# A change to a kernel

A Trainium2 kernel in raw Bass. Each change is traced through the code before it is run; then its result is given, and at the end why.

## The inputs

From the reference program:

~~~python
kernel_name = 'mk_seq_preln_d1_jaxref_r4_6bef95'
~~~

The reference program's inputs, by name, type and shape:

~~~text
L0_attn_x: float32 [16, 512, 256]
L0_attn_Wq: float32 [256, 256]
L0_attn_bq: float32 [256]
L0_attn_Wk: float32 [256, 256]
L0_attn_bk: float32 [256]
L0_attn_Wv: float32 [256, 256]
L0_attn_bv: float32 [256]
L0_attn_Wo: float32 [256, 256]
L0_attn_bo: float32 [256]
L0_attn_J_attn: float32 [16, 16, 16]
L0_attn_lambda_attn: float32 []
L0_ffn_ln_scale: float32 [256]
L0_ffn_ln_bias: float32 [256]
L0_ffn_gate_w: float32 [8, 256]
L0_ffn_Wg: float32 [8, 256, 512]
L0_ffn_Wu: float32 [8, 256, 512]
L0_ffn_Wd: float32 [8, 512, 256]
L0_ffn_sWg: float32 [256, 512]
L0_ffn_sWu: float32 [256, 512]
L0_ffn_sWd: float32 [512, 256]
~~~

## The kernel

This version passes the check below. Parts that the changes do not touch are left out, as marked.

~~~python
import concourse.bass as bass
from concourse import mybir
from contextlib import ExitStack
F32 = mybir.dt.float32
F32R = mybir.dt.float32r
BF16 = mybir.dt.bfloat16
I32 = mybir.dt.int32
ALU = mybir.AluOpType
ACT = mybir.ActivationFunctionType
AX = mybir.AxisListType
P = 128
NB, S, D = 16, 512, 256
H, HD = 16, 16
KT = D // P
TT = S // P
NT = NB * TT
HG = 4
G = H // HG
PG = P // HD
NE, INTER = 8, 512
IT = INTER // P
EPS = 1e-5
MASK = -1e30
NSLOT = 2 * NT + NE - 1
ZR = 3
EARLY = 4
LEAD = 7
STEPS = G * TT
STACK = 3 * 2 * HD
MROW = STACK
LOADS = 16 * 12
PROLOGUE, TAIL = -1, NB
SHARED_FIRST = 9
class Batch:
    def __init__(self, i, off):
        self.i, self.off = i, off
        self.v = off if isinstance(i, int) and i == 0 else i * 2 + off
        self.par = off % 2
        self.fixed = isinstance(i, int)
    def plus(self, k):
        return Batch(self.i, self.off + k)
    def half(self):
        return self.off // 2 if self.fixed else self.i + self.off // 2
    def at_least(self, n):
        return (not self.fixed) or self.off >= n
    def at_most(self, n):
        return (not self.fixed) or self.off <= n
def over_batches(eng, batch):
    batch(Batch(0, PROLOGUE))
    batch(Batch(0, 0))
    with eng.Fori(0, NB // 2 - 2) as i:
        batch(Batch(i, 1))
        batch(Batch(i, 2))
    for last in (NB - 3, NB - 2, NB - 1, TAIL):
        batch(Batch(0, last))
PIECES = [
    (0, 0, "xt", 0, 1), (0, 1, "xt", 1, 1),
# ... lines 58 to 66 stand in the diff
    (10, 0, "ont", 1, -1),
    (11, 0, "out", 0, -1),
    (12, 0, "out", 1, -1),
    (13, 0, "ot", 2, 0), (13, 1, "mt", 0, 1),
    (14, 0, "gt", 0, -1), (14, 1, "gt", 1, -1),
    (15, 1, "lg", 0, -1),
]
PER_BATCH = {"xt": 2, "k": 2, "q": 2, "qj": 2, "v": 2, "mt": G, "ot": G, "ont": 2, "out": 2, "gt": 2, "lg": 1}
def piece_exists(b, rel):
    d = b.plus(rel)
    return d.at_least(0) and d.at_most(NB - 1)
def pieces_at(b, n, place):
    found = []
    for at, (step, pl, kind, j, rel) in enumerate(PIECES):
        if step == n and pl == place and piece_exists(b, rel):
            found.append((kind, j, b.plus(rel), piece_before(b, at)))
    return found
def piece_before(b, at):
    for bb, upto in ((b, at), (b.plus(-1), len(PIECES))):
        if bb.fixed and bb.off < PROLOGUE:
            return None
        for _, _, kind, j, rel in reversed(PIECES[:upto]):
            if piece_exists(bb, rel):
                return kind, j, bb.plus(rel)
    return None
def slot(d, g):
    return HG * (2 * d.par + g if g < 2 else 2 + g)
def build(nc, x, wqT, bq, wkT, bk, wvT, bv, woT, bo, J, lam, lns, lnb, gwT, Wg, Wu, Wd, sWg, sWu, sWd, out):
    x_v = x.rearrange("b (t p) d -> b p t d", p=P)
    k_parts = nc.dram_tensor("k_parts", [2, 2, 2, H, HD, S], F32, kind="Internal").ap()
    q_parts = nc.dram_tensor("q_parts", [2, 2, 2, H, HD, S], F32, kind="Internal").ap()
    x1_d = nc.dram_tensor("x1_d", [NB, P, TT, D], F32, kind="Internal").ap()
    ys_d = nc.dram_tensor("ys_d", [NT, P, D], F32, kind="Internal").ap()
    xs_d = nc.dram_tensor("xs_d", [NSLOT * P, D], F32, kind="Internal").ap()
    yo_d = nc.dram_tensor("yo_d", [NSLOT * P, D], F32, kind="Internal").ap()
    top = ExitStack()
    with top:
        def sbt(ctx, name, shape, dt=F32):
            return ctx.enter_context(nc.sbuf_tensor(name, shape, dt))
        ident = sbt(top, "ident", [P, P])
        ones = sbt(top, "ones", [P, P])
        mv2 = sbt(top, "mv2", [P, NT, 2])
        eps = sbt(top, "eps", [P, 1])
        gws = sbt(top, "gws", [P, KT, NE])
        gwb = sbt(top, "gwb", [P, KT, NE])
        logits = sbt(top, "logits", [P, NT, NE])
        xs_zeroed = top.enter_context(nc.semaphore("xs_zeroed"))
        with ExitStack() as c:
            attention_stage(nc, c, sbt, x_v, wqT, bq, wkT, bk, wvT, bv, woT, bo, J, lam,
                            k_parts, q_parts, x1_d, xs_d, ident, ones, mv2, eps, xs_zeroed,
                            lns, lnb, gwT, gws, gwb, logits)
        with ExitStack() as c:
            moe_stages(nc, c, sbt, gws, gwb, logits, Wg, Wu, Wd, sWg, sWu, sWd, out,
                       x1_d, ys_d, xs_d, yo_d, ident, ones, mv2, eps)
def attention_stage(nc, ctx, sbt, x_v, wqT, bq, wkT, bk, wvT, bv, woT, bo, J, lam,
                    k_parts, q_parts, x1_d, xs_d, ident, ones, mv2, eps, xs_zeroed,
                    lns, lnb, gwT, gws, gwb, logits):
    def sb(name, shape, dt=F32):
        return sbt(ctx, name, shape, dt)
    def sem(name):
        return ctx.enter_context(nc.semaphore(name))
    wq = sb("wq", [P, KT, D])
    wk = sb("wk", [P, KT, D])
    wv = sb("wv", [P, KT, D])
    wo = sb("wo", [P, KT, D])
    bq_c = sb("bq_c", [P, 2])
    bk_c = sb("bk_c", [P, 2])
    bv_b = sb("bv_b", [P, D])
    bo_b = sb("bo_b", [P, D])
    lam_b = sb("lam_b", [P, 1])
    jb = sb("jb", [P, 2, P])
    ident_bf = sb("ident_bf", [P, P], BF16)
    mask_bf = sb("mask_bf", [P, P], BF16)
    mv1 = sb("mv1", [P, NT, 2])
    rstd1 = sb("rstd1", [P, NT])
# ... lines 142 to 147 stand in the diff
        bi = sbt(c1, "ln_bi", [P, KT])
        xs1 = sbt(c1, "xs1", [P, EARLY, TT, D])
        s_w = nc.alloc_semaphore("s_w")
        s_j = nc.alloc_semaphore("s_j")
        s_x = [nc.alloc_semaphore(f"s_x{r}") for r in range(EARLY)]
        s_jz = nc.alloc_semaphore("s_jz")
        s_id0 = nc.alloc_semaphore("s_id0")
        s_id = nc.alloc_semaphore("s_id")
        s_st = nc.alloc_semaphore("s_st")
        s_ag = nc.alloc_semaphore("s_ag")
        s_ep = nc.alloc_semaphore("s_ep")
        s_sq = nc.alloc_semaphore("s_sq")
        block = c1.enter_context(nc.Block())
        @block.sync
        def _(sp):
            for r in range(EARLY):
                sp.dma_start(xs1[:, r], x_v[r]).then_inc(s_x[r], 16)
            sp.wait_ge(s_w, 16 * 16)
            sp.nop(nofuse=True)
            sp.wait_ge(s_j, 16 * H)
            sp.nop(nofuse=True)
        @block.scalar
        def _(act):
            for t, src in ((wq, wqT), (wk, wkT), (wv, wvT), (wo, woT)):
                act.dma_start(t[:], src.rearrange("(k p) n -> p k n", p=P)).then_inc(s_w, 16)
            for g in range(2):
                for t, src in ((bq_c, bq), (bk_c, bk)):
                    act.dma_start(t[:, g:g + 1], src[g * P:(g + 1) * P].rearrange("(p o) -> p o", o=1)).then_inc(s_w, 16)
            act.dma_start(bv_b[:], bv.rearrange("(o n) -> o n", o=1).to_broadcast([P, D])).then_inc(s_w, 16)
            act.dma_start(bo_b[:], bo.rearrange("(o n) -> o n", o=1).to_broadcast([P, D])).then_inc(s_w, 16)
            act.dma_start(lam_b[:], lam.rearrange("(o n) -> o n", o=1).to_broadcast([P, 1])).then_inc(s_w, 16)
            act.dma_start(gw[:], gwT.rearrange("(k p) n -> p k n", p=P)).then_inc(s_w, 16)
            for k in range(KT):
                for t, src in ((sc, lns), (bi, lnb)):
                    act.dma_start(t[:, k:k + 1], src[k * P:(k + 1) * P].rearrange("(p o) -> p o", o=1)).then_inc(s_w, 16)
            act.wait_ge(s_jz, 1)
            for h in range(H):
                r = (h % PG) * HD
                act.dma_start(jb[r:r + HD, h // PG, r:r + HD], J[h]).then_inc(s_j, 16)
            act.wait_ge(s_ep, 1)
            act.wait_ge(s_ag, EARLY * TT)
            nc.scalar.activation(rstd1[:, 0:EARLY * TT], mv1[:, 0:EARLY * TT, 1], ACT.Sqrt, bias=eps[:, 0:1]).then_inc(s_sq, 1)
        @block.gpsimd
        def _(pool):
            nc.gpsimd.memset(jb[:], 0.0).then_inc(s_jz, 1)
            nc.gpsimd.memset(zrows[:], 0.0)
            nc.gpsimd.memset(ident[:], 0.0).then_inc(s_id0, 1)
            nc.gpsimd.memset(ident_bf[:], 0.0).then_inc(s_id0, 1)
            nc.gpsimd.memset(mask_bf[:], 0.0).then_inc(s_id0, 1)
            nc.gpsimd.memset(ones[:], 1.0).then_inc(s_id0, 1)
            pool.wait_ge(s_id0, 4)
            for t in (ident, ident_bf):
                nc.gpsimd.affine_select(out=t[:], in_=t[:], compare_op=ALU.not_equal, fill=1.0, base=0,
# ... lines 201 to 206 stand in the diff
                nc.gpsimd.tensor_scalar(gwb[:, k], gw[:, k], bi[:, k:k + 1], None, ALU.mult)
            pool.wait_ge(s_j, 16 * H)
            nc.gpsimd.tensor_scalar(jb[:], jb[:], lam_b[:, 0:1], None, ALU.mult).then_inc(s_id, 1)
        @block.vector
        def _(dve):
            nc.vector.memset(eps[:], EPS).then_inc(s_ep, 1)
            for r in range(EARLY):
                dve.wait_ge(s_x[r], 16)
                if r >= 2:
                    dve.wait_ge(s_ag, (r - 1) * TT)
                for t in range(TT):
                    nc.vector.bn_stats(st1[:, r % 2, t], xs1[:, r, t]).then_inc(s_st, 1)
                dve.wait_ge(s_st, (r + 1) * TT)
                for t in range(TT):
                    nc.vector.bn_aggr(mv1[:, r * TT + t], st1[:, r % 2, t]).then_inc(s_ag, 1)
# ... lines 222 to 228 stand in the diff
    th = sb("th", [P, 2, S])
    part = {n: sb("part_" + n, [P, 2, S], F32R) for n in ("kh", "kl", "th", "tl")}
    vt = sb("vt", [P, 2, TT, H, 2 * HD])
    probs = sb("probs", [P, 2, HG, S])
    mx = sb("mx", [P, 2, TT, HG])
    nm = sb("nm", [P, TT, P], F32R)
    mT = sb("mT", [P, S], F32R)
    osb = sb("osb", [P, S])
    rec = sb("rec", [P, TT, HG])
    on = sb("on", [P, 2, TT, D])
    onT = sb("onT", [P, KT, S])
    xres = sb("xres", [P, TT, D])
    st2 = sb("st2", [P, TT, 6])
    mvs = sb("mvs", [P, TT, 2])
    pace = sb("pace", [1, 2])
    ps_rows = [ctx.enter_context(nc.psum_tensor(f"ps_rows{r}", [P, S], F32)) for r in range(2)]
    ps_cols = [ctx.enter_context(nc.psum_tensor(f"ps_cols{r}", [P, 2, S], F32)) for r in range(2)]
    ps_o = ctx.enter_context(nc.psum_tensor("ps_o", [P, S], F32))
    ps_m = ctx.enter_context(nc.psum_tensor("ps_m", [P, S], F32))
    rows_ready = sem("rows_ready")
    max_done = sem("max_done")
    nm_ready = sem("nm_ready")
    nmh_ready = sem("nmh_ready")
    mrow_loaded = sem("mrow_loaded")
    cols_ready = sem("cols_ready")
    exp_done = sem("exp_done")
    sel_done = sem("sel_done")
    pv_done = sem("pv_done")
    o_taken = sem("o_taken")
    ready = {k: sem(k + "_ready") for k in PER_BATCH}
    taken = {k: sem(k + "_taken") for k in PER_BATCH}
    x_loaded = sem("x_loaded")
    xn_ready = sem("xn_ready")
    xres_loaded = sem("xres_loaded")
    xres_ready = sem("xres_ready")
    kth_done = sem("kth_done")
    hi_done = sem("hi_done")
    thi_done = sem("thi_done")
    lo_done = sem("lo_done")
    tlo_done = sem("tlo_done")
    lin_out = [sem(f"lin_out{r}") for r in range(2)]
    tan_out = [sem(f"tan_out{r}") for r in range(2)]
    stack01 = [sem(f"stack01_{r}") for r in range(2)]
    stack23 = [sem(f"stack23_{r}") for r in range(2)]
    rec_ready = sem("rec_ready")
    x1_stored = [sem(f"x1_stored{r}") for r in range(2)]
    st2_ready = sem("st2_ready")
    mvs_ready = sem("mvs_ready")
    const_ready = sem("const_ready")
    ring_loaded = [sem(f"ring_loaded{r}") for r in range(4)]
    st1_ready = sem("st1_ready")
    mv1_ready = sem("mv1_ready")
    root1 = sem("root1")
    rstd1_ready = sem("rstd1_ready")
    ring = [probs[:, r // 2, r % 2 * 2:r % 2 * 2 + 2].rearrange("p h s -> p (h s)").rearrange("p (t d) -> p t d", t=TT)
            for r in range(4)]
    def count(kind, j, b):
        return b.v * PER_BATCH[kind] + j + 1
    def unit(b, n):
        m = n + LEAD
        return b.plus(m // STEPS), (m % STEPS) // TT, m % TT
    block = ctx.enter_context(nc.Block())
    @block.tensor
    def _(pe):
        def piece(b, n, place):
            for kind, j, d, before in pieces_at(b, n, place):
                if before:
                    pe.wait_ge(taken[before[0]], count(*before))
                if kind == "xt":
                    pe.wait_ge(xn_ready, d.v + 1)
                    for t in range(TT):
                        mm = nc.tensor.transpose(ps_m[:, t * P:(t + 1) * P], xn[:, t, j * P:(j + 1) * P], ident[:])
                elif kind in ("k", "q"):
                    pe.wait_ge(taken["xt"], count("xt", 1, d))
                    w = wk if kind == "k" else wq
                    for k in range(KT):
                        mm = nc.tensor.matmul(ps_m[:], w[:, k, j * P:(j + 1) * P], xT[:, k], start=k == 0, stop=k == KT - 1)
                elif kind == "qj":
                    pe.wait_ge(kth_done, d.v * 4 + 3 + j)
                    mm = nc.tensor.matmul(ps_m[:], jb[:, j], th[:, j], start=True, stop=True)
                elif kind == "v":
                    for tt in range(2):
                        t = 2 * j + tt
                        for k in range(KT):
                            mm = nc.tensor.matmul(ps_m[:, tt * D:(tt + 1) * D], xT[:, k, t * P:(t + 1) * P], wv[:, k],
                                                  start=k == 0, stop=k == KT - 1)
                elif kind == "mt":
                    pe.wait_ge(nm_ready, d.v * G + j + 1)
                    for t in range(TT):
                        mm = nc.tensor.transpose(ps_m[:, t * P:(t + 1) * P], nm[:, t].bitcast(F32), ident[:])
                elif kind == "ot":
                    pe.wait_ge(o_taken, d.v * G + j + 1)
                    for t in range(TT):
                        mm = nc.tensor.transpose(ps_m[:, t * P:(t + 1) * P], osb[:, t * P:(t + 1) * P], ident[:])
                elif kind == "ont":
                    pe.wait_ge(taken["ot"], count("ot", G - 1, d))
                    for t in range(TT):
                        mm = nc.tensor.transpose(ps_m[:, t * P:(t + 1) * P], on[:, d.par, t, j * P:(j + 1) * P], ident[:])
                elif kind == "out":
                    pe.wait_ge(taken["ont"], count("ont", 1, d))
                    for tt in range(2):
                        t = 2 * j + tt
                        for k in range(KT):
                            mm = nc.tensor.matmul(ps_m[:, tt * D:(tt + 1) * D], onT[:, k, t * P:(t + 1) * P], wo[:, k],
                                                  start=k == 0, stop=k == KT - 1)
                elif kind == "gt":
                    pe.wait_ge(taken["out"], count("out", 1, d))
                    for t in range(TT):
                        mm = nc.tensor.transpose(ps_m[:, t * P:(t + 1) * P], xres[:, t, j * P:(j + 1) * P], ident[:])
                elif kind == "lg":
                    pe.wait_ge(taken["gt"], count("gt", 1, d))
                    for t in range(TT):
                        for k in range(KT):
                            mm = nc.tensor.matmul(ps_m[:, t * NE:(t + 1) * NE], onT[:, k, t * P:(t + 1) * P], gws[:, k],
                                                  start=k == 0, stop=k == KT - 1)
                mm.then_inc(ready[kind], 1)
        def rows(b, n, h):
            d, g, it = unit(b, n)
            if not (d.at_least(0) and d.at_most(NB - 1)):
                return
            first = d.fixed and d.off == 0 and g == 0 and it == 0 and h < 2
            if g != 1 and it == 0 and h == 0:
                if g == 0:
                    pe.wait_ge(stack01[d.par], (d.half() + 1) * LOADS)
                else:
                    pe.wait_ge(stack23[g - 2], (d.v + 1) * LOADS)
            if not first:
                pe.wait_ge(max_done, d.v * (STEPS * HG) + (g * TT + it) * HG + h - 1)
            hh = slot(d, g) + h
            bank = ps_rows[h % 2]
            nc.tensor.matmul(bank[:, 0:(it + 1) * P], qs[0:STACK, hh, it * P:(it + 1) * P],
                             ks[0:STACK, hh, 0:(it + 1) * P], start=True, stop=False)
            nc.tensor.matmul(bank[:, it * P:(it + 1) * P], ident_bf[:], mask_bf[:], start=False, stop=True)\
                .then_inc(rows_ready, 1)
        def cols(b, n, pair):
            g, jt = n // TT, n % TT
            if pair == 0 and jt == 0:
                pe.wait_ge(mrow_loaded, (b.v * G + g + 1) * 16 * HG)
            if not (b.fixed and b.off == 0 and n == 0):
                pe.wait_ge(exp_done, (b.v * STEPS + n) * 2 + pair - 1)
            for e in range(2):
                hh = slot(b, g) + 2 * pair + e
                mm = nc.tensor.matmul(ps_cols[pair][:, e, jt * P:S], ks[0:MROW + 2, hh, jt * P:(jt + 1) * P],
                                      qs[0:MROW + 2, hh, jt * P:S], start=True, stop=True)
            mm.then_inc(cols_ready, 1)
        def pv(b, n):
            g, jt = n // TT, n % TT
            pe.wait_ge(sel_done, b.v * STEPS + n + 1)
            if n == 0:
                pe.wait_ge(taken["v"], count("v", 1, b))
            if jt == 0 and not (b.fixed and b.off == 0 and g == 0):
                pe.wait_ge(o_taken, b.v * G + g)
            for h in range(HG):
                mm = nc.tensor.matmul(ps_o[2 * HD * h:2 * HD * (h + 1), jt * P:S], vt[:, b.par, jt, g * HG + h],
                                      probs[:, n % 2, h, jt * P:S], start=jt == 0, stop=jt == TT - 1)
            mm.then_inc(pv_done, 1)
# ... lines 385 to 390 stand in the diff
                rows(b, n, 1)
                piece(b, n, 0)
                rows(b, n, 2)
                if att:
                    cols(b, n, 1)
                rows(b, n, 3)
                if n > 0 and att:
                    pv(b, n - 1)
# ... lines 399 to 405 stand in the diff
        def piece(b, n, place):
            for kind, j, d, _ in pieces_at(b, n, place):
                if kind == "xt":
                    act.wait_ge(ready[kind], count(kind, j, d))
                    nc.scalar.activation(xT[:, j], ps_m[:], ACT.Copy).then_inc(taken[kind], 1)
                elif kind in ("k", "q"):
                    c = 0 if kind == "k" else 2
                    act.wait_ge(taken[kind], count(kind, j, d))
                    if kind == "k":
                        if d.at_least(1):
                            act.wait_ge(ready["qj"], d.v * 2 + j - 1)
                    else:
                        act.wait_ge(tlo_done, d.v * 2 + 1 + j)
                    nc.scalar.activation(th[:, j], lin[:, j], ACT.Tanh, scale=1.0 if kind == "k" else 4.0)\
                        .then_inc(kth_done, 1)
                    if kind == "q" or d.at_least(1):
                        act.wait_ge(lin_out[j], (d.v * 2 + c // 2) * 32)
                    nc.scalar.activation(part["kh"][:, j], lin[:, j], ACT.Copy).then_inc(hi_done, 1)
                    if kind == "k":
                        if d.at_least(1):
                            act.wait_ge(tan_out[j], d.v * 64)
                        act.wait_ge(kth_done, d.v * 4 + j + 1)
                        nc.scalar.activation(part["th"][:, j], th[:, j], ACT.Copy).then_inc(thi_done, 1)
                elif kind == "qj":
                    act.wait_ge(ready[kind], count(kind, j, d))
                    act.wait_ge(tan_out[j], d.v * 64 + 32)
                    nc.scalar.activation(part["th"][:, j], ps_m[:], ACT.Copy).then_inc(thi_done, 1)
                elif kind == "mt":
                    act.wait_ge(ready[kind], count(kind, j, d))
                    if j > 0 or d.at_least(1):
                        act.wait_ge(mrow_loaded, (d.v * G + j) * 16 * HG)
                    nc.scalar.activation(mT[0:2 * HG], ps_m[0:2 * HG], ACT.Copy).then_inc(taken[kind], 1)
                elif kind in ("ont", "gt"):
                    act.wait_ge(ready[kind], count(kind, j, d))
                    nc.scalar.activation(onT[:, j], ps_m[:], ACT.Copy).then_inc(taken[kind], 1)
        def exps(b, n, pair):
            g, jt = n // TT, n % TT
            act.wait_ge(cols_ready, (b.v * STEPS + n) * 2 + pair + 1)
            if pair == 0 and not (b.fixed and b.off == 0 and n < 2):
                act.wait_ge(pv_done, b.v * STEPS + n - 1)
            nc.scalar.activation(probs[:, n % 2, 2 * pair:2 * pair + 2, jt * P:S], ps_cols[pair][:, :, jt * P:S],
                                 ACT.Exp).then_inc(exp_done, 1)
        def o_copy(b, g):
            act.wait_ge(pv_done, b.v * STEPS + (g + 1) * TT)
            if g > 0 or b.at_least(1):
                act.wait_ge(ready["ot"], b.v * G + g)
            nc.scalar.activation(osb[:], ps_o[:], ACT.Copy).then_inc(o_taken, 1)
        def batch(b):
            att = b.at_least(0) and b.at_most(NB - 1)
            for n in range(STEPS):
                if b.fixed and b.off == PROLOGUE and n == 14:
                    act.wait_ge(mv1_ready, NB - EARLY)
                    nc.scalar.activation(rstd1[:, EARLY * TT:], mv1[:, EARLY * TT:, 1], ACT.Sqrt, bias=eps[:, 0:1]).then_inc(root1, 1)
                if att:
                    exps(b, n, 0)
                piece(b, n, 0)
                if att:
                    exps(b, n, 1)
                if n % TT == 0:
                    if n > 0 and att:
                        o_copy(b, n // TT - 1)
                    if n == 0 and b.at_least(1):
                        o_copy(b.plus(-1), G - 1)
                piece(b, n, 1)
        over_batches(act, batch)
    @block.vector
    def _(dve):
        def layer_norm(d):
            dve.wait_ge(x_loaded, (d.v + 1) * 16)
            for t in range(TT):
                if d.fixed:
                    m, r = mv1[:, d.off * TT + t, 0:1], rstd1[:, d.off * TT + t:d.off * TT + t + 1]
                else:
                    m = mv1[:, bass.ds(d.v * TT + t, 1), 0]
                    r = rstd1[:, bass.ds(d.v * TT + t, 1)]
                ts = nc.vector.tensor_scalar(xn[:, t], xn[:, t], m, r, ALU.subtract, ALU.mult)
            ts.then_inc(xn_ready, 1)
        def maximum(b, n, h):
            d, g, it = unit(b, n)
            if not (d.at_least(0) and d.at_most(NB - 1)):
                return
            gb = g % 2
            dve.wait_ge(rows_ready, d.v * (STEPS * HG) + (g * TT + it) * HG + h + 1)
            nc.vector.tensor_reduce(mx[:, gb, it, h:h + 1], ps_rows[h % 2][:, 0:(it + 1) * P], AX.X, ALU.max)\
                .then_inc(max_done, 1)
            if it == TT - 1 and h == HG - 1:
                dve.wait_ge(max_done, d.v * (STEPS * HG) + (g + 1) * TT * HG)
                if g > 0 or d.at_least(1):
                    dve.wait_ge(ready["mt"], d.v * G + g)
                pair = nm[:, :, 0:2 * HG].rearrange("p t (h two) -> p t h two", two=2)
# ... lines 496 to 500 left out
        def piece(b, n, place):
            for kind, j, d, _ in pieces_at(b, n, place):
                if kind in ("xt", "mt", "ont", "gt"):
# ... lines 504 to 513 left out
                elif kind == "qj":
# ... lines 515 to 525 left out
                elif kind == "ot":
                    pso = ps_m[:].rearrange("p (t h e) -> p t h e", t=TT, h=HG)
                    nc.vector.reciprocal(rec[:], pso[:, :, :, HD]).then_inc(rec_ready, 1)
                    dve.wait_ge(rec_ready, d.v * G + j + 1)
                    nc.vector.tensor_tensor(
                        on[:, d.par, :, j * HG * HD:(j + 1) * HG * HD].rearrange("p t (h e) -> p t h e", h=HG),
                        pso[:, :, :, 0:HD], rec[:].unsqueeze(3).to_broadcast([P, TT, HG, HD]), ALU.mult)\
                        .then_inc(taken[kind], 1)
                elif kind == "lg":
                    at = d.v * TT
                    nc.vector.tensor_copy(logits[:, at:at + TT] if d.fixed else logits[:, bass.ds(at, TT)],
# ... lines 537 to 540 left out
                    nc.vector.tensor_tensor(x1, ps_m[:].rearrange("p (t e) -> p t e", t=2), x1, ALU.add)\
                        .then_inc(taken[kind], 1)
        def statistics(d, t):
            if t == 0 or t == 2:
                dve.wait_ge(taken["out"], count("out", t // 2, d))
            nc.vector.bn_stats(st2[:, t], xres[:, t]).then_inc(st2_ready, 1)
            if t == TT - 1:
                dve.wait_ge(st2_ready, (d.v + 1) * TT)
                nc.vector.tensor_copy(pace_v[:], eps[0:1])
                for k in range(TT):
                    s_ = nc.vector.bn_aggr(mvs[:, k], st2[:, k])
                s_.then_inc(mvs_ready, 1)
                dve.wait_ge(mvs_ready, d.v + 1)
                at = d.v * TT
                nc.vector.tensor_copy(mv2[:, at:at + TT] if d.fixed else mv2[:, bass.ds(at, TT)], mvs[:])
        def statistics1(k):
            dve.wait_ge(ring_loaded[k % 4], (k // 4 + 1) * 16)
            if k >= 2:
                dve.wait_ge(mv1_ready, k - 1)
            for t in range(TT):
                nc.vector.bn_stats(st1[:, k % 2, t], ring[k % 4][:, t]).then_inc(st1_ready, 1)
            dve.wait_ge(st1_ready, (k + 1) * TT)
            for t in range(TT):
                a = nc.vector.bn_aggr(mv1[:, (EARLY + k) * TT + t], st1[:, k % 2, t])
            a.then_inc(mv1_ready, 1)
        def batch(b):
            for n in range(STEPS):
                if b.fixed and b.off == PROLOGUE and n < NB - EARLY:
                    statistics1(n)
                if b.fixed and b.off == 0 and n == 0:
                    dve.wait_ge(root1, 1)
                    nc.vector.reciprocal(rstd1[:, EARLY * TT:], rstd1[:, EARLY * TT:]).then_inc(rstd1_ready, 1)
                    dve.wait_ge(rstd1_ready, 1)
                maximum(b, n, 0)
                maximum(b, n, 1)
                piece(b, n, 0)
                maximum(b, n, 2)
                maximum(b, n, 3)
                piece(b, n, 1)
                if 11 <= n < 11 + TT and piece_exists(b, -1):
                    statistics(b.plus(-1), n - 11)
                if n == 9 and b.plus(2).at_most(NB - 1):
                    layer_norm(b.plus(2))
        layer_norm(Batch(0, 0))
        nc.vector.memset(nm[:].bitcast(F32), 0.0).then_inc(const_ready, 1)
        nc.vector.memset(vt[:, :, :, :, HD:2 * HD], 1.0).then_inc(const_ready, 1)
        over_batches(dve, batch)
    @block.gpsimd
    def _(pool):
        def piece(b, n, place):
            for kind, j, d, _ in pieces_at(b, n, place):
                if kind in ("k", "q"):
                    c = 0 if kind == "k" else 2
                    pool.wait_ge(hi_done, d.v * 4 + c + j + 1)
                    if kind == "q" or d.at_least(1):
                        pool.wait_ge(lin_out[j], (d.v * 2 + c // 2) * 32)
                    nc.gpsimd.tensor_tensor(part["kl"][:, j], lin[:, j], part["kh"][:, j].bitcast(F32), ALU.subtract)\
                        .then_inc(lo_done, 1)
                    if kind == "k":
                        pool.wait_ge(thi_done, d.v * 4 + j + 1)
                        if d.at_least(1):
                            pool.wait_ge(tan_out[j], d.v * 64)
                        nc.gpsimd.tensor_tensor(part["tl"][:, j], th[:, j], part["th"][:, j].bitcast(F32), ALU.subtract)\
                            .then_inc(tlo_done, 1)
        def select(b, n):
            jt = n % TT
            pool.wait_ge(exp_done, (b.v * STEPS + n) * 2 + 2)
            nc.gpsimd.tensor_tensor(pace[:, n % 2:n % 2 + 1], eps[0:1], eps[0:1], ALU.add)
            blk = probs[:, n % 2, :, jt * P:(jt + 1) * P]
            nc.gpsimd.affine_select(out=blk, in_=blk, compare_op=ALU.is_ge, fill=0.0, base=0,
                                    pattern=[[0, HG], [1, P]], channel_multiplier=-1).then_inc(sel_done, 1)
        def batch(b):
            att = b.at_least(0) and b.at_most(NB - 1)
            for n in range(STEPS):
                piece(b, n, 0)
                if att:
                    select(b, n)
                piece(b, n, 1)
                if n == 6 and piece_exists(b, -1):
                    d = b.plus(-1)
# ... lines 621 to 627 stand in the diff
        assert NSLOT == (NB - 1) * ZR * ZR
        xs_z = xs_d.rearrange("(a p s) d -> a p (s d)", p=P, s=ZR)
        def store(d, kind, j, row, done, tile, out_sem):
            dram = k_parts if kind == "k" else q_parts
            sp.wait_ge(*done)
            sp.nop(nofuse=True)
            sp.dma_start(dram[d.par, row[0], row[1], j * PG:(j + 1) * PG].rearrange("h r t -> (h r) t"), part[tile][:, j].bitcast(F32))\
                .then_inc(out_sem[j], 16)
        def store_parts(d, kind, j):
            if kind == "k" and j == 0 and d.at_least(2):
                sp.wait_ge(stack23[1], (d.v - 1) * LOADS)
                sp.nop(nofuse=True)
            if kind in ("k", "q"):
                n = d.v * 4 + (0 if kind == "k" else 2) + j + 1
                store(d, kind, j, (0, 0), (hi_done, n), "kh", lin_out)
                store(d, kind, j, (1, 0), (lo_done, n), "kl", lin_out)
            if kind in ("k", "qj"):
                n = d.v * 4 + (0 if kind == "k" else 2) + j + 1
                store(d, kind, j, (0, 1), (thi_done, n), "th", tan_out)
                store(d, kind, j, (1, 1), (tlo_done, d.v * 2 + j + 1) if kind == "k" else (taken["qj"], count("qj", j, d)),
                      "tl", tan_out)
        def load_stack(d, g, groups, stack, dram, pair, done, sides=(0, 1)):
            for a, part_no in enumerate(pair):
                for c in sides:
                    r = (2 * a + c) * HD
                    sp.dma_start(stack[r:r + HD, slot(d, g):slot(d, g) + HG * groups].bitcast(F32),
                                 dram[d.par, part_no, c, HG * g:HG * (g + groups)].rearrange("h r t -> r h t"))\
                        .then_inc(done, 16)
        KEY_PARTS, QUERY_PARTS = (0, 1, 0), (0, 0, 1)
        def load_keys01(d):
            for j in range(2):
                sp.wait_ge(lin_out[j], d.v * 64 + 32)
                sp.nop(nofuse=True)
                sp.wait_ge(tan_out[j], d.v * 64 + 32)
                sp.nop(nofuse=True)
            if d.at_least(2):
                sp.wait_ge(cols_ready, (d.v - 1) * STEPS * 2)
                sp.nop(nofuse=True)
            load_stack(d, 0, 2, ks, k_parts, KEY_PARTS, stack01[d.par])
        def load_queries01(d, side):
            for j in range(2):
                sp.wait_ge((lin_out, tan_out)[side][j], (d.v + 1) * 64)
                sp.nop(nofuse=True)
            load_stack(d, 0, 2, qs, q_parts, QUERY_PARTS, stack01[d.par], (side,))
        def load_group(d, g):
            if d.at_least(1):
                sp.wait_ge(cols_ready, ((d.v - 1) * STEPS + (g + 1) * TT) * 2)
                sp.nop(nofuse=True)
            load_stack(d, g, 1, ks, k_parts, KEY_PARTS, stack23[g - 2])
            load_stack(d, g, 1, qs, q_parts, QUERY_PARTS, stack23[g - 2])
        def max_rows(d, g):
            sp.wait_ge(taken["mt"], d.v * G + g + 1)
            sp.nop(nofuse=True)
            for h in range(HG):
                sp.dma_start(qs[MROW:MROW + 2, slot(d, g) + h].bitcast(F32), mT[2 * h:2 * h + 2, :].bitcast(F32)).then_inc(mrow_loaded, 16)
        def x_of(view, d):
            return view[d.off] if d.fixed else view[bass.ds(d.v, 1)].rearrange("o p t e -> (o p) t e")
        def batch(b):
            for n in range(STEPS):
                if b.fixed and b.off == PROLOGUE and n < NB - EARLY - 4:
                    sp.wait_ge(st1_ready, (n + 1) * TT)
                    sp.dma_start(ring[n % 4], x_v[EARLY + 4 + n]).then_inc(ring_loaded[n % 4], 16)
                if n == 3 and b.plus(2).at_most(NB - 1):
                    sp.wait_ge(ready["xt"], (b.v + 2) * 2)
                    sp.nop(nofuse=True)
                    sp.dma_start(xn[:], x_of(x_v, b.plus(2))).then_inc(x_loaded, 16)
                if n == 0 and b.at_least(0) and b.at_most(NB - 1):
                    load_group(b, 3)
                for place in range(2):
                    for kind, j, d, _ in pieces_at(b, n, place):
                        if kind in ("k", "q", "qj"):
                            store_parts(d, kind, j)
                            if (kind, j) == ("q", 1):
                                load_keys01(d)
                            if (kind, j) == ("qj", 1):
                                load_queries01(d, 0)
                                load_queries01(d, 1)
                        elif kind == "mt":
                            max_rows(d, j)
                        elif kind == "out":
# ... lines 708 to 712 left out
                if n in (9, 10, 11) and b.at_least(0) and b.at_most(NB - 2):
                    at = b.v * ZR + n - 9
                    dest = xs_z[at] if b.fixed else xs_z[bass.ds(at, 1)].rearrange("o p n -> (o p) n")
                    sp.dma_start(dest, zrows[:]).then_inc(xs_zeroed, 16)
# ... lines 717 to 752 left out
class SharedExpert:
    def __init__(self, nc, ctx, sbt, tag, base, count, weights, x1_d, ys_d, ident, mv2, rstd2):
        def sb(name, shape, dt=F32):
            return sbt(ctx, name + tag, shape, dt)
        def sem(name):
            return ctx.enter_context(nc.semaphore(name + tag))
        self.nc, self.base, self.count, self.weights = nc, base, count, weights
# ... lines 760 to 766 left out
        self.x2T = sb("x2T", [P, 2, 2, KT, S], F32R)
        self.sg = sb("sg", [P, 2, S])
        self.h = sb("h", [P, 2, S])
        self.hT = sb("hT", [P, 2, 2, IT, S], F32R)
        self.ysb = sb("ysb", [P, 2, 2, 2, D])
        self.xin = sb("xin", [P, TT, D])
        self.ps_t = [ctx.enter_context(nc.psum_tensor(f"ps_t{r}" + tag, [P, S], F32)) for r in range(2)]
        self.ps_g = [ctx.enter_context(nc.psum_tensor(f"ps_g{r}" + tag, [P, S], F32)) for r in range(2)]
        self.ps_u = [ctx.enter_context(nc.psum_tensor(f"ps_u{r}" + tag, [P, S], F32)) for r in range(2)]
# ... lines 776 to 796 left out
    def batch_of(self, view, s):
        return view[self.base + s.off] if s.fixed else view[bass.ds(s.v + self.base, 1)].rearrange("o p t d -> (o p) t d")
# ... lines 799 to 906 left out
    def norm(self, dve, s):
# ... lines 908 to 912 left out
        for t in range(TT):
            at = (s.v + self.base) * TT + t
            if s.fixed:
# ... lines 916 to 967 left out
def route_stage(nc, ctx, sbt, x1_d, xall, ones, mv2, eps, rstd2, logits, gws, gwb, pos, wgt, slot_e):
    def sb(name, shape, dt=F32):
        return sbt(ctx, name, shape, dt)
    def sem(name):
        return nc.alloc_semaphore(name)
# ... lines 973 to 989 left out
    base = sb("base", [P, NE])
# ... lines 991 to 1088 left out
        then(nc.vector.scalar_tensor_tensor(out=b[:], in0=oh[0][:], scalar=-2.0, in1=prob[:], op0=ALU.mult, op1=ALU.add))
# ... lines 1090 to 1120 left out
def scatter_stage(nc, ctx, sbt, shared_weights, x1_d, xall, ys_d, xs_d, ident, mv2, rstd2, pos):
# ... lines 1122 to 1161 left out
    def _(dve):
# ... lines 1163 to 1166 left out
        def norm_tile(s, c):
            at = s.v * 2 * TT + c
            k = slice(at, at + 1) if s.fixed else bass.ds(at, 1)
            tile = xall[:, at] if s.fixed else xall[:, k].rearrange("p o e -> p (o e)")
            mean = mv2[:, at, 0:1] if s.fixed else mv2[:, k, 0]
            if s.at_least(1) or c >= RING:
                dve.wait_ge(scattered[c % RING], (s.v * 2 * TT // RING + c // RING if s.fixed else s.v * (2 * TT // RING) + c // RING) * 32)
# ... lines 1174 to 1208 left out
def expert_stage(nc, ctx, sbt, Wg, Wu, Wd, xs_d, yo_d, ident, slot_e):
    def sb(name, shape, dt=F32):
        return sbt(ctx, name, shape, dt)
# ... lines 1212 to 1266 left out
    def rows_of(view, s):
        return view[s.off] if s.fixed else view[bass.ds(s.v, 1)].rearrange("o p d -> (o p) d")
# ... lines 1269 to 1303 left out
    def _(pe):
        def expert(s):
            at = slot_e[0:1, s.off:s.off + 1] if s.fixed else slot_e[0:1, bass.ds(s.v, 1)]
# ... lines 1307 to 1426 left out
def combine_stage(nc, ctx, sbt, shared_weights, x1_d, yo_d, ys_d, out, ident, mv2, rstd2, pos, wgt):
# ... lines 1428 to 1444 left out
    def round_of(view, s):
        return view[s.off] if s.fixed else view[bass.ds(s.v, 1)].rearrange("o p t d -> (o p) t d")
# ... lines 1447 to 1449 left out
    def _(sp):
        def load_acc(s):
            if s.at_least(2):
                sp.wait_ge(stored[s.par], s.half() * 16)
                sp.nop(nofuse=True)
                last = s.fixed and s.off == ROUNDS - 1
                for r in range(2):
                    stored_r = (NB - BASE + 1 - r) // 2 if last else s.half() - (1 if r > s.par else 0)
                    if last or not s.fixed or stored_r > 0:
# ... lines 1459 to 1469 left out
        def step(s):
# ... lines 1471 to 1477 left out
            if s.fixed and s.off == ROUNDS - 1:
# ... lines 1479 to 1496 left out
    def _(pool):
        def stage(s, c):
# ... lines 1499 to 1503 left out
            src = pos[:, at] if s.fixed else pos[:, bass.ds(at, 1)].rearrange("p o r -> p (o r)")
# ... lines 1505 to 1510 left out
        def step(s):
            for c in range(2 * TT):
                stage(s, c)
                if not (s.fixed and s.off == 0 and c == 0):
# ... lines 1515 to 1519 left out
    def _(dve):
        def add_tile(s, c):
            dve.wait_ge(gathered[c], s.v * 32 + 32)
            at = s.v * (2 * TT) + c
            k = slice(at, at + 1) if s.fixed else bass.ds(at, 1)
# ... lines 1525 to 1541 left out
def kernel(**inputs):
# ... lines 1543 to 1561 left out
    args.append(nc.dram_tensor("out_0_dram", (NB, S, D), F32, kind="ExternalOutput").ap())
# ... lines 1563 to 1565 left out
~~~

## The check

Each version is built for the chip and then run in the instruction-level simulator with its race detector on. The run must end, and the outputs must be finite and agree with the reference within bounds. A version can fail by a data race, a semaphore race, a deadlock, NaN or inf, wrong values, a read of memory that it has not written, or a refusal by the build. The simulator fills memory that was never written with NaN and refuses most reads of bytes that still belong to an earlier tile. The race detector takes semaphore waits and drains, with what follows from them, as order. Queue order serves between TensorE's matmuls and transposes, except in the row-tile case below; on another engine it does not order a compute instruction's write after an earlier compute instruction's read, whatever the distance. It also counts as data races, when nothing orders them, two engines on one PSUM bank and 32-partition quadrant, reads included; two matmuls from different row tiles of one tiling mode into one bank and quadrant; and two Pool instructions in which different Q7 cores both read or both write the same 16 partitions, the cores being counted from each operand's start partition. A wait on an engine's compute instruction covers its earlier compute instructions. Most reads of SBUF or PSUM bytes last written under another tensor's name are refused, padding included.

## Change 1, to the kernel above

~~~diff
--- before.py
+++ after.py
@@ -58,9 +58,9 @@
     (1, 0, "ot", 3, -1), (1, 1, "mt", 1, 0),
     (2, 0, "k", 0, 1), (2, 1, "k", 1, 1),
     (3, 0, "q", 0, 1), (3, 1, "q", 1, 1),
-    (4, 0, "qj", 0, 1), (4, 1, "qj", 1, 1),
-    (5, 0, "ot", 0, 0), (5, 1, "mt", 2, 0),
-    (6, 1, "v", 0, 1),
+    (4, 0, "qj", 0, 1),
+    (5, 0, "ot", 0, 0), (5, 1, "qj", 1, 1),
+    (6, 0, "mt", 2, 0), (6, 1, "v", 0, 1),
     (7, 1, "v", 1, 1),
     (8, 0, "ont", 0, -1),
     (9, 0, "ot", 1, 0), (9, 1, "mt", 3, 0),
@@ -142,6 +142,7 @@
     st1 = sb("st1", [P, 2, TT, 6])
     zrows = sb("zrows", [P, ZR * D])
     pace_v = sb("pace_v", [1, 1])
+    ks = sb("ks", [P, 6 * HG, S], F32R)
     with nc.cleanup_on_exit(), ExitStack() as c1:
         gw = sbt(c1, "gw", [P, KT, NE])
         sc = sbt(c1, "ln_sc", [P, KT])
@@ -201,6 +202,7 @@
                                         pattern=[[-1, P]], channel_multiplier=1).then_inc(s_id, 1)
             nc.gpsimd.affine_select(out=mask_bf[:], in_=mask_bf[:], compare_op=ALU.is_ge, fill=MASK, base=0,
                                     pattern=[[-1, P]], channel_multiplier=1).then_inc(s_id, 1)
+            nc.gpsimd.memset(ks[MROW:P].bitcast(F32), 1.0)
             pool.wait_ge(s_w, 16 * 16)
             for k in range(KT):
                 nc.gpsimd.tensor_scalar(gws[:, k], gw[:, k], sc[:, k:k + 1], None, ALU.mult)
@@ -222,7 +224,6 @@
             dve.wait_ge(s_sq, 1)
             nc.vector.reciprocal(rstd1[:, 0:EARLY * TT], rstd1[:, 0:EARLY * TT])
     qs = sb("qs", [P, 6 * HG, S], F32R)
-    ks = sb("ks", [P, 6 * HG, S], F32R)
     xn = sb("xn", [P, TT, D])
     xT = sb("xT", [P, KT, S])
     lin = sb("lin", [P, 2, S])
@@ -385,6 +386,8 @@
         def batch(b):
             att = b.at_least(0) and b.at_most(NB - 1)
             for n in range(STEPS):
+                if b.fixed and b.off == PROLOGUE and n == 8:
+                    pe.wait_ge(const_ready, 2)
                 rows(b, n, 0)
                 if att:
                     cols(b, n, 0)
@@ -399,7 +402,6 @@
                 if n == 0 and b.at_least(1):
                     pv(b.plus(-1), STEPS - 1)
                 piece(b, n, 1)
-        pe.wait_ge(const_ready, 3)
         over_batches(pe, batch)
     @block.scalar
     def _(act):
@@ -621,7 +623,6 @@
                     pool.wait_ge(xres_loaded, (d.v + 1) * 16)
                     nc.gpsimd.tensor_tensor(xres[:], xres[:], bo_b[:].unsqueeze(1).to_broadcast([P, TT, D]), ALU.add)\
                         .then_inc(xres_ready, 1)
-        nc.gpsimd.memset(ks[MROW:P].bitcast(F32), 1.0).then_inc(const_ready, 1)
         over_batches(pool, batch)
     @block.sync
     def _(sp):
~~~

### Trace

1. The diff, hunk by hunk.
- `PIECES`: `qj` 1 moves from (step 4, place 1) to (5, 1); `mt` 2 moves from (5, 1) to (6, 0). Touches `ps_m`, `mT`, `part["th"]`, `taken`/`ready`, `tan_out`, `stack01`, `mrow_loaded`, `nm_ready`.
- `ks` [128, 24, 512] F32R is allocated before the first block instead of after it.
- First block, Pool: new `memset(ks[MROW:P], 1.0)`, no increment.
- The old `ks` allocation goes.
- TensorE: `wait_ge(const_ready, 2)` at PROLOGUE, n == 8.
- TensorE: the opening `wait_ge(const_ready, 3)` goes.
- Second block, Pool: the `ks` memset and its increment go.

2. Space. `ks` is 24·512·4 = 49,152 B per partition. The first block adds `xs1` = 4·4·256·4 = 16,384 B, weights 4·2,048 B and small tiles: under 90 KiB. The second block holds the same tensors as before. Neither total moves near the limit.

3. The moved memset. `MROW` = 3·2·16 = 96, so partitions 96..127, a float32 view in SBUF, on Pool: legal. Its neighbours write `mask_bf` and `gws`, other bytes. Counted from each operand's start partition, do cores clash? `ks[96:128]` is touched by no other Pool instruction; other tensors start at 0, and `jb`, `zrows` memsets are whole-height. The readers are `cols` on `ks[0:MROW + 2]` in the second block. The memset is followed on Pool by `tensor_scalar(jb...).then_inc(s_id, 1)`; `gwb` and `zrows`, also written without increments, cross the same block end. The writer uses the name `ks`, which now outlives `c1`. `load_stack` writes rows 0..95 only, disjoint.

4. `const_ready` count. Printed increments: `memset(nm)` and `memset(vt[..., HD:2*HD])` on VectorE, 2 in all; the Pool one is gone. The wait for 2 is the final total, so only one set of increments meets it. Lines 717 to 752 are left out; any other use of `const_ready` there cannot be seen.

5. What does TensorE read before n == 8 of the prologue? `unit(b, n)`: m = n + 7 < 16 gives batch −1 for n ≤ 8, so `rows` returns; `att` is false. Pieces with rel 1: `xt`, `k`, `q`, `qj`, `v`, reading `xn`, `xT`, `th`, `jb`, `ident`, weights. `nm` is first read at (13, 1) `mt` 0, `vt` at `pv` of batch 0; both follow the wait. VectorE's `v` piece writes `vt` columns 0:HD, on its own queue, bytes disjoint from the memset. The removed wait also implied `layer_norm(Batch(0,0))` done; `pe.wait_ge(xn_ready, 1)` still covers that. `ring` loads and `ks` loads never depended on TensorE's wait for rows 96+.

6. `ps_m` chain. `piece_before` follows list order, which matches step order: qj0 (4,0), ot0 (5,0), qj1 (5,1), mt2 (6,0), v0 (6,1). Batch 0: ot0 waits `taken["qj"]` ≥ count(qj,0,1) = 3; qj1 waits `taken["ot"]` ≥ 1; mt2 waits `taken["qj"]` ≥ 4; v0 waits `taken["mt"]` ≥ 3. Prologue: qj1 waits qj0 (1), v0 waits qj1 (2). Batch 15: rel 1 pieces vanish, mt2 waits `taken["ot"]` ≥ 61. Order within each kind is unchanged, so `thi_done` (k0,k1,qj0,qj1) counts hold.

7. Is `mt` 2 late enough and early enough? Group 2 rows: m = 8..11, n = 1..4, so `nm_ready` 3 comes at step 4. `nm` is rewritten for group 3 at m = 15, n = 8, after `dve.wait_ge(ready["mt"], d.v*G + 3)`; mt2 at step 6 meets it. `cols` of group 2 at n = 8 waits `mrow_loaded` ≥ (4b+3)·64; SP issues `max_rows(d, 2)` at step 6. ScalarE's copy waits `mrow_loaded` ≥ (4b+2)·64 from step 1. No cycle forms.

8. `max_rows(d, 2)` writes `qs[96:98, 16..19]`. Earlier reader: `cols` of group 2 in batch b−1, steps 8..11, covered through `taken["mt"]` ← `ready["mt"]`, a later TensorE instruction. Group 2's `load_group` call is left out (lines 708 to 712 or nearby); it fills rows 0..95, disjoint.

9. `qj` 1 later. SP now stores th/tl and runs `load_queries01` at step 5, waiting `tan_out[j]` ≥ (d.v+1)·64. First consumer: `rows` with m = 16, n = 9, waiting `stack01[par]` ≥ (half+1)·192. `load_keys01` still precedes at step 3. The `qs` slot overwrite is covered by that function's `cols_ready` wait on SP. `th[:, 1]` is rewritten at the next k1 after `ready["qj"]` ≥ 2·d.v + j − 1; for d = 1, j = 1 that is 2, qj1 of batch 0, correct. In qj1, ScalarE and VectorE both read `ps_m`; the ordering via `thi_done` lies in lines 515 to 525, left out, indexed by d and j, not by step. SP's wait on `taken["qj"]` at step 5 blocks no DMA that steps ≤ 5 need.

10. Weighing. Counts, slots and chains close; no printed line gives a race, cycle or unwritten read. The riskiest new access is `cols` reading `ks[96:98]` without its own semaphore, closed by the first block's end after `then_inc(s_id, 1)`; next is `nm`, closed by `pe.wait_ge(const_ready, 2)`. The forecast is a pass.

Verdict before the run: it passes the check (chance of passing: 85 in 100).

### Result

The version failed with a data race.

~~~text
RaceCondition: Serialization hazard (Pool instruction with Q7 core 6 writing SBUF partitions 96-111 then Pool instruction with Q7 core 0 writing SBUF partitions 96-111): the earlier instruction is Pool instruction #14 and engine Pool is only synchronized with Pool instructions through #10 when the current instruction issues; two Q7 cores both reading, or both writing, the same 16 SBUF partitions at the same time can corrupt data and hang the Pool engine (seen on trn2 hardware). Make the Pool engine wait for the earlier instruction's completion before it issues the current one.
Earlier instruction:
I-113 :  PL TensorScalarAffineSelect out=[dt.bfloat16@mask_bf_set:[[128, 128], [1, 128]]] in=[R[Pool_val_-246811958_114], dt.bfloat16@mask_bf_set:[[128, 128], [1, 128]]] base=0 pattern=[[-1, 128]] channel_multiplier=1 compare_op=AluOpType.is_ge fill_value=nan  update:S[s_id]++1
Current instruction:
I-116 :  PL Memset out=[dt.float32@ks_set+1179648:[[12288, 32], [1, 12288]]] mode=Const constant=1065353216 
~~~

## Trying a fix

The message pairs Pool instruction #14, the `affine_select` on `mask_bf`, with the new `memset(ks[MROW:P].bitcast(F32), 1.0)`; Pool is synchronized only through #10. Cores are counted from each operand's start partition. `mask_bf` starts at 0, so core 6 writes 96-111; `ks[MROW:P]` starts at 96, so core 0 writes them. The added memset line sets this off, since `pool.wait_ge(s_id0, 4)` precedes the selects. Step 3 listed these starts but concluded no clash. The same slip stands behind the memset: `gws` starts at 0, and `wait_ge(s_w, 16 * 16)` counts loads only. A repair in place needs a wait or an explicit drain on Pool on both sides. Three selects bring `s_id` to 3; an increment on the memset brings 4. Waiting in place keeps the memset ahead of the weights wait.

~~~diff
--- before.py
+++ after.py
@@ -203,5 +203,7 @@
             nc.gpsimd.affine_select(out=mask_bf[:], in_=mask_bf[:], compare_op=ALU.is_ge, fill=MASK, base=0,
                                     pattern=[[-1, P]], channel_multiplier=1).then_inc(s_id, 1)
-            nc.gpsimd.memset(ks[MROW:P].bitcast(F32), 1.0)
+            pool.wait_ge(s_id, 3)
+            nc.gpsimd.memset(ks[MROW:P].bitcast(F32), 1.0).then_inc(s_id, 1)
+            pool.wait_ge(s_id, 4)
             pool.wait_ge(s_w, 16 * 16)
             for k in range(KT):
~~~

The wait for 3 covers both identity selects, the mask select and all earlier Pool work; the wait for 4 covers the memset before `gws`. The increment on `jb` then makes 5, and no printed line of the first block waits on `s_id` otherwise, so no count breaks. Both waits are met by earlier Pool instructions, so no deadlock arises. The remaining risk is a second fault in the moved pieces or the later `const_ready` wait, partly behind left-out lines. Chance of passing: 87 in 100.

The patched version passed the check.

The run confirms that the patched version passes the check; it was not run on a chip. The patch cures the fault with real order and keeps what the change set out to do; of its lines only the memset's differs, by an added increment. It gives up only overlap between neighbouring Pool instructions around the memset. The wait for 4, ahead of `gws`, was not tested alone. The memset could instead follow the `jb` scaling, after a wait on that instruction's increment; it would then rely on the first block's end for order against the Pool work of the second block, and it was not run.

## Why change 1 failed

The deciding rule is the check's: two Pool instructions in which different Q7 cores write the same 16 partitions need a wait or a drain, or what follows from them, between them, in whatever tensors. Before the change the memset was the first Pool instruction of the second block, where the first block's end likely ordered it.

The Trainium skill's "GPSIMD Engine Reference" confirms that consecutive Pool instructions are no barrier between cores. The hazard is real on trn2; whether the two cores meet depends on timing.

The trace in hindsight. Step 3 asked the right question and answered it per tensor: "`ks[96:128]` is touched by no other Pool instruction; other tensors start at 0". It assumed that a clash needs the same bytes ("other bytes"), while the check's rule speaks of partitions. The second half of the quoted sentence, set beside `MROW` = 96, is the evidence for the clash. Step 10's "no printed line gives a race, cycle or unwritten read" is therefore wrong: it weighed the readers of `ks` and `nm`, not the memset's neighbours on Pool.

To carry over. When a Pool compute instruction is moved or added and its operands do not start at the same partition as those of its neighbours, map cores to partitions for it and for the Pool instructions on both sides that no wait orders against it, whatever tensors they touch. Where different cores both read or both write the same 16 partitions, the later instruction needs order after the earlier one's completion: an explicit Pool drain, or a wait on its increment, or on anything that follows from its completion, such as the increment of a later Pool compute instruction.
